# A change to a kernel

A Trainium2 kernel in raw Bass for eight cores. Each change is traced through the code before it is run; then its result is given, and at the end why.

## The inputs

From the reference program:

~~~python
kernel_name = 'mk_macaron_d1_jaxref_r2_fcdcc5'
_drawn_inputs = setup_inputs
def setup_inputs(seed: int=0):
    np.random.seed(seed)
    _w = jnp.asarray
    def _L0_attn_setup():
        import jax, jax.numpy as jnp
        import numpy as np
        import math
        B, T, D, H = (2, 1024, 512, 16)
        DH = D // H
        def _rope_tensor(t, dh):
            pos = jnp.arange(t, dtype=jnp.float32)
            angles = pos[:, None] / 10000.0 ** (jnp.arange(0, dh, 2, dtype=jnp.float32) / dh)
            rope = jnp.stack([jnp.cos(angles), jnp.sin(angles)], axis=-1).reshape(t, dh)
            return rope
        def _rotate(x):
            return jnp.stack([-x[..., 1::2], x[..., 0::2]], axis=-1).reshape(x.shape)
        key = jax.random.key(seed)
        k1, k2, k3 = jax.random.split(key, 3)
        x = jax.random.normal(k1, (B, T, D), dtype=jnp.float32)
        Wqkv = jax.random.normal(k2, (3 * D, D), dtype=jnp.float32) * 0.02
        bqkv = jnp.zeros((3 * D,), dtype=jnp.float32)
        Wproj = jax.random.normal(k3, (D, D), dtype=jnp.float32) * 0.02
        bproj = jnp.zeros((D,), dtype=jnp.float32)
        return {'x': x, 'Wqkv': Wqkv, 'bqkv': bqkv, 'Wproj': Wproj, 'bproj': bproj}
    _L0_attn_in = _L0_attn_setup()
    def _L0_ffn_setup():
        import jax, jax.numpy as jnp
        import numpy as np
        D_MODEL = 512
        M = 64
        INNER = 16
        key = jax.random.key(seed)
        ks = jax.random.split(key, 9)
        def init(k, shape, fan_in):
            bound = 1.0 / np.sqrt(fan_in)
            return jax.random.uniform(k, shape, jnp.float32, -bound, bound)
        x = jax.random.normal(ks[0], (16, 2048, D_MODEL), dtype=jnp.float32)
        Win = init(ks[1], (D_MODEL, M), D_MODEL)
        bin_ = init(ks[2], (M,), D_MODEL)
        W1 = init(ks[3], (M, INNER), 1)
        b1 = init(ks[4], (M, INNER), 1)
        W2 = init(ks[5], (M, INNER), INNER)
        b2 = init(ks[6], (M,), INNER)
        Wout = init(ks[7], (M, D_MODEL), M)
        bout = init(ks[8], (D_MODEL,), M)
        return {'x': x, 'Win': Win, 'bin_': bin_, 'W1': W1, 'b1': b1, 'W2': W2, 'b2': b2, 'Wout': Wout, 'bout': bout}
    _L0_ffn_in = _L0_ffn_setup()
    _d = {'L0_attn_x': _L0_attn_in['x'], 'L0_attn_Wqkv': _L0_attn_in['Wqkv'], 'L0_attn_bqkv': _L0_attn_in['bqkv'], 'L0_attn_Wproj': _L0_attn_in['Wproj'], 'L0_attn_bproj': _L0_attn_in['bproj'], 'L0_ffn_Win': _L0_ffn_in['Win'], 'L0_ffn_bin_': _L0_ffn_in['bin_'], 'L0_ffn_W1': _L0_ffn_in['W1'], 'L0_ffn_b1': _L0_ffn_in['b1'], 'L0_ffn_W2': _L0_ffn_in['W2'], 'L0_ffn_b2': _L0_ffn_in['b2'], 'L0_ffn_Wout': _L0_ffn_in['Wout'], 'L0_ffn_bout': _L0_ffn_in['bout']}
    _x0 = _d['L0_attn_x']
    _d['L0_attn_x'] = jax.random.normal(jax.random.fold_in(jax.random.key(seed), 1), (4, 2048, 512), dtype=_x0.dtype)
    del _x0
    return _d
def setup_inputs(seed=0):
    import zlib
    import numpy as np
    out = dict(_drawn_inputs(seed))
    spreads = {'L0_attn_bqkv': (0.0, 0.1), 'L0_attn_bproj': (0.0, 0.1)}
    factors = {'L0_ffn_bin_': 8.0}
    for name, (base, spread) in spreads.items():
        noise = np.random.default_rng([zlib.crc32(name.encode()), seed]).standard_normal(out[name].shape)
        drawn = base * np.exp(spread * noise) if base else spread * noise
        out[name] = jnp.asarray(drawn.astype(out[name].dtype))
    for name, factor in factors.items():
        out[name] = (out[name] * factor).astype(out[name].dtype)
    return out
~~~

## The kernel

This version passes the check below. Parts that the changes do not touch are left out, as marked.

~~~python
from contextlib import ExitStack
import numpy as np
import concourse.bass as bass
from concourse import mybir
F32 = mybir.dt.float32
F32R = mybir.dt.float32r
BF16 = mybir.dt.bfloat16
ALU = mybir.AluOpType
ACT = mybir.ActivationFunctionType
AX_X = mybir.AxisListType.X
P = 128
B, S, D, H = 4, 2048, 512, 16
DH = D // H
CORES = 8
PARTNERS = CORES // B
M, INNER = 64, 16
KC = D // P
GT = 4
GTOK = GT * P
# ... lines 20 to 24 left out
NE = M * INNER // P
# ... lines 26 to 34 left out
TURNED = [(j, half) for j in range(GT) for half in range(2) if half == 1 or j in OWN_TILES]
# ... lines 36 to 39 left out
T_USES = [("turn", n, kc) for n in range(2) for kc in range(KC)]
F_USES = [("s",)] + [("hidden", j) for j in range(NE)] + [("inner",)] + [("ffn", j) for j in range(GT)]
Q_USES = [("qkv", j, n) for j in range(GT) for n in range(2) if n > 0 or j in OWN_TILES] + [
    ("qkv", j, 2) for j in range(GT)]
WISH = (6, 6, 0, 6, 0)
class FirstClock:
# ... lines 46 to 49 left out
        self.banks = {k: [0.0, 0.0] for k in "tfqr"}
        self.uses = dict.fromkeys("tfqr", 0)
        self.done = {}
    def hold(self, engine, ready, time):
        self.now[engine] = max(self.now[engine], ready) + time
        return self.now[engine] + self.HOP
    def bank(self, kind):
        return {"turn": "t", "qkv": "q", "turn_qk": "r"}.get(kind, "f")
    def needs(self, g, x):
        kind, *n = x
        at = {"s": [(g, *T_USES[KC - 1])], "hidden": [(g, "s")], "inner": [(g, "hidden", NE - 1)],
              "ffn": [(g, "inner"), (g - 1, "stats", 1)],
              "qkv": [(g, *T_USES[-1])]}.get(kind, [])
        if kind == "stats":
            at = [(g, "ffn", GT - 1)] if n == [1] else [(g - 2, "norm", 1)]
        elif kind == "norm":
            at = [(g, "stats", *n), (g - 1, "turn", n[0], KC - 1)]
        elif kind == "turn":
            at = [(g, "norm", n[0]), (g - 1, *(Q_USES[-1] if n[0] == 1 else F_USES[0]))]
        elif kind == "qkv" and n[1] < 2:
            at = at + [(g - 1, "rope", n[0])]
        elif kind == "rope":
            at = [(g, "qkv", n[0], 1)]
        elif kind == "turn_qk":
            at = [(g, "rope", TURNED[n[0]][0])]
        ready = max([self.done.get(y, 1e9) for y in at if y[0] >= 0], default=0.0)
# ... lines 76 to 81 left out
    def take(self, g, x):
        kind, *n = x
        if kind in self.TENSOR:
            b = self.bank(kind)
            slot = self.uses[b] % 2
            done = self.hold("pe", self.start(g, x), self.TENSOR[kind])
            self.uses[b] += 1
            if kind in ("turn", "s", "turn_qk", "hidden", "inner"):
                done = self.hold("act", done, 0.5)
            if kind not in ("hidden", "inner"):
                done = self.hold("dve", done, 1.2 if kind == "ffn" else 0.6)
            self.banks[b][slot] = done
        elif kind == "stats":
            done = self.hold("dve", self.needs(g, x), 3.6 if n == [0] else 1.6)
        elif kind == "norm":
            done = self.hold("dve", self.hold("act", self.needs(g, x), 0.4), 2.2)
        else:
            own = n[0] in OWN_TILES
            done = self.hold("dve", self.hold("pool", self.needs(g, x), 4.9 if own else 2.5), 1.1 if own else 0.6)
        self.done[g, *x] = done
def first_steps():
    clock, out = FirstClock(), []
# ... lines 104 to 119 left out
def norms_and_projections(nc, sem, small, ps, w, x_in_all, x_mid, pairs, q_t, k_t, v_all):
    steps = first_steps()
# ... lines 122 to 128 left out
    with ExitStack() as ctx:
        def sb(n, shape, dt=F32):
            return ctx.enter_context(nc.sbuf_tensor("f_" + n, shape, dt))
# ... lines 132 to 151 left out
        bias_in, masks_in, win_high, win_low = sem("bias_in"), sem("masks_in"), sem("win_high"), sem("win_low")
# ... lines 153 to 165 left out
        q_done, q_free, v_out = sem("q_done"), sem("q_free"), sem("v_out")
# ... lines 167 to 175 left out
        def wait_f_bank(eng, g, n):
            m = n - F_BANKS
            owner = f_owner[m]
            nth = f_nth[m] - (f_per[owner] if m < 0 else 0)
            eng.wait_ge(f_free[owner], g * f_per[owner] + (SLOT_CREDIT + nth))
# ... lines 181 to 183 left out
        def slot_of(g):
            return g // 2, g % 2
        def sync_part(sp, load_first_operands, load_early_operands):
# ... lines 187 to 240 left out
            def store_x(g):
                _, slot = slot_of(g)
                wait_f_taken(sp, g, ("ffn", GT - 1))
                rows = bass.ds(g * GTOK // PARTNERS, GTOK // PARTNERS)
# ... lines 245 to 288 left out
        def tensor_part(pe, beside):
# ... lines 290 to 294 left out
            def turn(g, n, kc):
# ... lines 296 to 299 left out
                for j in range(GT):
                    mm = pe.transpose(ps_t[:, use % 2, P * j:P * j + P], xn[:, n, j, P * kc:P * kc + P], ident[:, :])
                mm.then_inc(t_done, 1)
            def inputs(g):
# ... lines 304 to 307 left out
                for kc in range(KC):
                    for w_part, x_part in SPLITS:
                        mm = pe.matmul(ps_f[:, use % 2, :], win[:, w_part, kc, :], xt[:, 0, x_part, kc, :],
                                       start=kc == 0 and (w_part, x_part) == SPLITS[0],
                                       stop=kc == KC - 1 and (w_part, x_part) == SPLITS[-1])
                mm.then_inc(f_done, 1)
# ... lines 314 to 321 left out
            def inner_out(g):
# ... lines 323 to 326 left out
                for j in range(NE):
                    lane = slice(DH * (j % 4), DH * (j % 4) + DH)
                    mm = pe.matmul(ps_f[lane, use % 2, :], w2[:, j, :], hid[:, j, :], start=j < 4, stop=j >= NE - 4)
                mm.then_inc(f_done, 1)
# ... lines 331 to 337 left out
            def project(g, j, n):
# ... lines 339 to 343 left out
                for kc in range(KC):
                    for x_part, w_part in SPLITS:
                        mm = pe.matmul(ps_q[:, use % 2, :], xt[:, 1, x_part, kc, P * j:P * j + P],
# ... lines 347 to 349 left out
                mm.then_inc(q_done, 1)
            def turn_heads(g, h):
# ... lines 352 to 355 left out
                for hg in range(NHG):
                    mm = pe.transpose(ps_r[:, h % 2, P * hg:P * hg + P],
                                      turned_in[:, tile % TURNED_SLOTS, D * half + P * hg:D * half + P * hg + P],
                                      ident[:, :])
                mm.then_inc(r_done, 1)
# ... lines 361 to 423 left out
        def vector_part(dve, beside):
# ... lines 425 to 514 left out
            for n, (g, (kind, *x)) in enumerate(steps):
# ... lines 516 to 526 left out
        def heads_stored(eng, groups):
            for slot in range(PARTS_SLOTS):
                eng.wait_ge(qk_out[slot], QK_OUT_CREDIT + groups * parts_uses * 32)
        def values_stored(eng, groups):
            eng.wait_ge(v_out, V_OUT_CREDIT + 16 * groups)
# ... lines 532 to 542 left out
        def stored(eng, groups=KG):
            heads_stored(eng, groups)
            eng.wait_ge(v_out, V_OUT_CREDIT + 16 * groups)
            for slot in range(2):
                eng.wait_ge(x_out[slot], 16 * (groups // 2))
        return {"steps": steps, "sync": sync_part, "gpsimd": gpsimd_part, "tensor": tensor_part, "scalar": scalar_part,
# ... lines 549 to 555 stand in the diff
SUM_LAG = 2
PAIR = 2
NARROW = ("pv", "sum", "den")
BESIDE_COST = 0.7
ROW_SLOTS = 8
ONES_ROWS = 2
MAX_ROWS = 3 * DH + ONES_ROWS
# ... lines 563 to 566 left out
FTOK = FT * P
# ... lines 568 to 587 left out
def chunk_width(g, r, c):
    return PARTNERS * P * ((GT * g + r) % PARTNERS + 1) if c == chunks_of(g, r) - 1 else GTOK
# ... lines 590 to 593 left out
    for hg, g in UNITS:
# ... lines 595 to 598 left out
    hg, g, h, r, c = x[1:]
    return r == GT - 1 and c == chunks_of(g, r) - 1
def main_steps():
    pairs = [(hg, g, t) for hg, g in UNITS for t in tiles_of(g) if t % PAIR == 0]
    out = []
    for n in range(len(pairs) + 1):
        if n < len(pairs):
            hg, g, first = pairs[n]
            for t in range(first, first + PAIR):
                out += [("st", hg, g, t, h) for h in range(HG)]
                out += [("cut", hg, g, t)] if triangular(g, t) else []
                out += [("add", hg, g, t) for some in sum_groups(g) if t in some[1:]]
        if n > 0:
# ... lines 612 to 620 left out
            if last:
                out.append(("take", hg, g))
# ... lines 623 to 625 left out
def tensor_time(step):
    whole = {"st": 0.23, "pv": 0.88, "den": 0.86, "sum": 0.86}.get(step[0], 0.0)
    return whole * (GTOK - first_query(*step[2:4])) / GTOK if whole else 0.0
def attention(nc, sem, steps, before, consts, ps, w, pairs, q_t, k_t, v_all, yt_all, memory):
    count, nth = {}, {}
    for x in steps:
        kind = adder(*x[1:3]) if x[0] == "add" else {"chunk": "top", "rows": "top"}.get(x[0])
        for k in (x[0], kind):
# ... lines 634 to 640 stand in the diff
    groups = [(x[1], x[2], x[3]) for x in steps if x[0] == "sum"]
    group_order = sorted(groups, key=lambda x: tile_at[x])
    slot_of_group = {x: n % SUM_SLOTS for n, x in enumerate(group_order)}
    assert groups == group_order
    unit_at = {u: n for n, u in enumerate(UNITS)}
    row_order = [x[1:] for x in steps if x[0] == "negate"]
    row_slot = {x: n % ROW_SLOTS for n, x in enumerate(row_order)}
    den_first, den_last, sums_before = {}, {}, {}
    n_sums = 0
    for x in steps:
# ... lines 651 to 654 left out
        elif x[0] == "take":
            sums_before[x] = n_sums
    q_sb, k_sb, v_sb, probs, sums, y_den = (memory[n] for n in ("q_sb", "k_sb", "v_sb", "probs", "sums", "y_den"))
# ... lines 658 to 663 left out
    scored, max_free, rows_taken = sem("scored"), sem("max_free"), sem("rows_taken")
    negated, high_done, high_back, rows_ready = sem("negated"), sem("high_done"), sem("high_back"), sem("rows_ready")
    st_done, exp_done, sums_used = sem("st_done"), sem("exp_done"), sem("sums_used")
# ... lines 667 to 674 left out
    def wait_probs(eng, hg, g, t):
        if triangular(g, t):
            eng.wait_ge(cut_done, nth["cut", hg, g, t])
        else:
            eng.wait_ge(exp_done, nth["st", hg, g, t, HG - 1])
    def cut(pool, zero, hg, g, t):
        c0 = first_query(g, t)
        pool.wait_ge(exp_done, nth["st", hg, g, t, HG - 1])
        block = probs[:, tile_at[hg, g, t] % PROB_SLOTS, :, c0:c0 + P]
        pool.affine_select(block, block, [[0, HG], [1, P]], ALU.is_ge, zero, base=0, channel_multiplier=-1)\
            .then_inc(cut_done, 1)
    def wait_adds(eng, hg, g, t):
        eng.wait_ge(adds_done[adder(hg, g)], nth[adder(hg, g), hg, g, t])
    def add_through(x):
        some = next(s for s in sum_groups(x[1]) if x[2] in s)
        return x[0], x[1], max(x[2], some[1])
    def main_done(eng, hg):
        last = (hg, QG - 1, tiles_of(QG - 1)[-1])
        eng.wait_ge(st_done, nth["st", *last, HG - 1])
        eng.wait_ge(tile_used, tile_at[last] + 1)
    def divided(g, first):
        return [x[2:] for x in steps if x[:2] == ("divide", NHG - 1)].index((g, first)) + 1
# ... lines 697 to 702 stand in the diff
    def load_qk(sp, hg, g, pieces=1, piece=0, landed=None):
        a = hg % 2
        for tile, source, parts, n_tok in ((k_sb[a], k_t, (0, 1, 0), S // QG), (q_sb[a], q_t, (0, 0, 1), GTOK)):
            width = n_tok // pieces
            at = g * n_tok + piece * width
            for n, part in enumerate(parts):
                src = source[hg, part, :, bass.ds(at, width)]
                sp.dma_start(tile[n:3 * DH:3, :, at:at + width].bitcast(F32),
# ... lines 711 to 749 left out
        for hg, g in UNITS:
# ... lines 751 to 769 left out
    def add(eng, hg, g, t):
        x = (hg, g, t)
        first = group_of[x]
        some = next(s for s in sum_groups(g) if t in s)
        c0 = first_query(g, t)
        out = sums[:, slot_of_group[first], :, c0:]
        if t == some[1]:
            n = groups.index(first)
# ... lines 778 to 780 left out
            source = probs[:, tile_at[hg, g, t - 1] % PROB_SLOTS, :, c0:]
# ... lines 782 to 785 left out
        eng.tensor_tensor(out, source, probs[:, tile_at[x] % PROB_SLOTS, :, c0:], ALU.add)\
           .then_inc(adds_done[adder(hg, g)], 1)
    def divide(eng, hg, g, first):
        n = unit_at[hg, g]
        end = next(e for f, e in pieces_of(hg) if f == first)
        eng.wait_ge(inverted, nth["invert", hg, g, end - 1])
        eng.wait_ge(y_taken, nth["take", hg, g])
# ... lines 793 to 802 stand in the diff
            if h == 0 and r == 0 and c == 0:
                pe.wait_ge(qk_early_in, 6 * 16)
        elif h == 0 and c == 0 and (r == 0 or early_rows(hg, g, r - 1)):
# ... lines 806 to 824 stand in the diff
        n, a = nth["st", hg, g, t, h] - 1, hg % 2
        if n == 0:
            before["banks_free"](pe)
        if t == 0 and h == 0 and (hg, g) in ROWS_SET:
            pe.wait_ge(ones_set, ROWS_SET[hg, g])
# ... lines 830 to 839 stand in the diff
    def products(pe, hg, g, t):
        x, a = (hg, g, t), hg % 2
        if t == 0:
            for half in range(g + 1):
                pe.wait_ge(v_in[a][half], (hg // 2 + 1) * 16)
            if unit_at[hg, g] > 0:
                of = UNITS[unit_at[hg, g] - 1]
                pe.wait_ge(y_taken, nth["take", *of])
        wait_probs(pe, hg, g, t)
        c0 = first_query(g, t)
        for h in range(HG):
            lane = slice(DH * h, DH * h + DH)
            mm = pe.matmul(ps[lane, Y_BANK, c0:GTOK], v_sb[a][:, t, lane], probs[:, tile_at[x] % PROB_SLOTS, h, c0:GTOK],
                           start=t == 0, stop=t == tiles_of(g)[-1])
        if x in group_of:
            mm.then_inc(tile_used, 1)
    def denominators(pe, kind, hg, g, t):
        x = (hg, g, t)
        c0 = first_query(g, t)
        if kind == "sum":
            some = next(s for s in sum_groups(g) if t in s)
            wait_adds(pe, hg, g, some[-1])
            source = sums[:, slot_of_group[x], :, :]
        else:
            source = probs[:, tile_at[x] % PROB_SLOTS, :, :]
        step = (kind, hg, g, t)
        if step == den_first[hg, g] and unit_at[hg, g] > 0:
            of = UNITS[unit_at[hg, g] - 1]
            pe.wait_ge(inverted, nth["invert", *of, GT - 1])
        for h in range(HG):
            mm = pe.matmul(ps[DH * h:DH * h + DH, DEN_BANK, c0:GTOK], ones[:, :], source[:, h, c0:GTOK],
                           start=step == den_first[hg, g], stop=step == den_last[hg, g])
        mm.then_inc(sums_used if kind == "sum" else tile_used, 1)
    def tensor_step(pe, kind, *x):
        if kind == "chunk":
            chunk(pe, *x)
        elif kind == "rows":
            rows(pe, *x)
        elif kind == "st":
# ... lines 879 to 881 left out
        elif kind in ("sum", "den"):
            denominators(pe, kind, *x)
    def scalar_step(act, kind, *x):
        if kind == "rows":
            hg, g, h = x
# ... lines 887 to 893 stand in the diff
            if h == 0 and tile >= PROB_SLOTS:
                earlier = tiles[tile - PROB_SLOTS]
                act.wait_ge(tile_used, tile - PROB_SLOTS + 1)
                if earlier in group_of:
                    wait_adds(act, *add_through(earlier))
            c0 = first_query(g, t)
            if n == 0:
# ... lines 901 to 907 stand in the diff
            n = unit_at[x]
            act.wait_ge(tile_used, tile_at[hg, g, tiles_of(g)[-1]] + 1)
            if n >= 2:
                act.wait_ge(y_out[n % 2], 16 * (n // 2))
            act.copy(y_den[:, n % 2, 0, :], ps[:, Y_BANK, :]).then_inc(y_taken, 1)
    def vector_step(dve, kind, *x):
        if kind == "chunk":
            hg, g, h, r, c = x
# ... lines 916 to 922 stand in the diff
                    before["masks_ready"](dve)
                mask = masks_bf[:, :, :].rearrange("p a k -> p (a k)")
                dve.tensor_tensor_reduce(scores, scores, mask[:, GTOK - width:GTOK], 1.0, MASK,
                                         ALU.add, ALU.max, largest).then_inc(max_free, 1)
            else:
                dve.tensor_reduce(largest, scores, AX_X, ALU.max).then_inc(max_free, 1)
        elif kind == "negate":
            hg, g, h = x
            slot = row_slot[x]
            dve.wait_ge(max_free, nth["chunk", hg, g, h, GT - 1, chunks_of(g, GT - 1) - 1])
# ... lines 933 to 936 left out
        elif kind == "high":
            slot = row_slot[x]
            dve.wait_ge(negated, nth["negate", *x] * (GT // PARTNERS))
            dve.tensor_reduce(neg_parts[:, slot, :, 0].bitcast(F32R), halves[:, slot, :, 0:1], AX_X, ALU.max)\
               .then_inc(high_done, 1)
        elif kind == "back":
            slot = row_slot[x]
            dve.wait_ge(high_done, nth["high", *x])
            dve.tensor_reduce(halves[:, slot, :, 1], neg_parts[:, slot, :, 0:1], AX_X, ALU.max, negate=True)\
               .then_inc(high_back, 1)
        elif kind == "low":
            slot = row_slot[x]
            dve.wait_ge(high_back, nth["back", *x])
            dve.tensor_reduce(neg_parts[:, slot, :, 1], halves[:, slot, :, :], AX_X, ALU.add)\
               .then_inc(rows_ready, 1)
        elif kind == "invert":
            hg, g, r = x
            n = unit_at[hg, g]
            if r == 0:
                dve.wait_ge(tile_used, tile_at[hg, g, tiles_of(g)[-1]] + 1)
                dve.wait_ge(sums_used, sums_before["take", hg, g])
# ... lines 958 to 960 left out
            dve.reciprocal(y_den[:, n % 2, 1, some], ps[:, DEN_BANK, some]).then_inc(inverted, 1)
    return {"sync": sync_part, "load_first_operands": load_first_operands,
            "load_early_operands": load_early_operands, "load_first_pairs": load_first_pairs, "gpsimd_start": gpsimd_start,
            "add": add, "cut": cut, "divide": divide, "tensor_step": tensor_step,
# ... lines 965 to 967 left out
            "exp_done": exp_done, "unit_at": unit_at,
            "exps": count["st"], "y_taken": y_taken, "takes": count["take"],
            "inverted": inverted, "inverses": count["invert"]}
FINAL_TENSOR_TIME = {"early": 1.95, "proj": 0.65, "turn": 0.22, "inputs": 1.3, "hidden": 0.11, "inner": 0.92, "out": 0.87}
EARLY_FROM = GT // FT
FINAL_STAT_TICKS = 2 * FT + 1
ROWS_OF, TURNED_OF = (0, 0, 0, 1), (0, 1, 0, 2)
# ... lines 975 to 988 left out
LOAD_AT, BESIDE_AT, BESIDE_PACE = (KG - 1, "qkv", 0, 1), (KG - 1, "qkv", 2, 1), 2.0
LEAD, PACE, SLACK, TOGETHER, FLUSH = 64, 1.0, 0.0, 0.3, 1.0
LOAD_EARLY_AT = (KG - 1, "turn_qk", 0)
class Clock:
    LOADED = 14.5
    RELOADED = 10.0
    HOP = {"pe": 0.28, "act": 0.16, "dve": 0.15, "pool": 0.15}
    FREED = 20.0
    LANDED = {(0, 1, 0): 8.0, (0, 1, 1): 28.0}
    SWITCH = 0.11
# ... lines 999 to 1010 stand in the diff
        start = max(self.now[engine], ready)
        self.now[engine] = start + time
        return start + time + self.HOP[engine]
    def matmul(self, kind, ready, time):
        switch = self.SWITCH if self.narrow != (kind in NARROW) else 0.0
        self.narrow = kind in NARROW
        return self.hold("pe", ready, time + switch)
# ... lines 1018 to 1023 stand in the diff
        kind = x[0]
# ... lines 1025 to 1031 stand in the diff
        if kind == "last_split":
            return self.done.get(("divide", NHG - 1, x[1] // EARLY_FROM, FT * (x[1] % EARLY_FROM)), 1e9)
        if kind == "norm":
            if x[1] >= EARLY_FROM and ("take", *UNITS[-1]) not in self.done:
                return 1e9
            n = had_before(ROWS_OF, x[1])
            return self.at("stats", x[1]) if n is None or ("turn", n, KC - 1) in self.done else 1e9
# ... lines 1039 to 1048 stand in the diff
            ready = max(self.at("st", hg, g, t, HG - 1), self.at("cut", hg, g, t))
            if t == 0:
                ready = max(ready, self.now["act"] if UNITS.index((hg, g)) else 0.0)
            return ready
        if kind == "sum":
            some = next(s for s in sum_groups(x[2]) if x[3] in s)
            return self.at("add", x[1], x[2], some[-1])
        if kind == "den":
# ... lines 1057 to 1062 stand in the diff
            elif kind == "proj":
                needs = [("last_split", f), ("early", f, x[2]) if f >= EARLY_FROM else ("bias", f)]
            elif kind == "turn":
                needs = [("norm", f)]
            elif kind == "inputs":
# ... lines 1068 to 1075 left out
            if n is not None and kind in ("turn", "inputs", "hidden", "inner"):
                needs.append({"turn": ("inputs", n), "inputs": ("hidden", n, NE - 1), "hidden": ("inner", n),
                              "inner": ("out", n, FT - 1)}[kind])
            ready = max([ready] + [self.done.get(y, 1e9) for y in needs])
            return ready
        return None
    def take(self, x):
        kind = x[0]
# ... lines 1084 to 1113 stand in the diff
            slot = self.slot_of[hg, g, t]
            self.slots[slot] = max(self.slots[slot], done)
        elif kind == "add":
            hg, g, t = x[1:]
            some = next(s for s in sum_groups(g) if t in s)
            if t == some[1]:
                self.group_slot = self.groups % SUM_SLOTS
                self.groups += 1
                self.done["slot", hg, g, some[0]] = self.group_slot
            ready = max(self.at("st", hg, g, t, HG - 1), self.at("cut", hg, g, t), self.sum_slots[self.done["slot", hg, g, some[0]]])
            columns = HG * (GTOK - first_query(g, t))
            if adder(hg, g) == "vector":
                done = self.hold("dve", ready, 0.1 + columns / 960.0)
            else:
                done = self.hold("pool", ready, 0.1 + columns / 456.0)
            for tile in (t, t - 1):
                self.slots[self.slot_of[hg, g, tile]] = max(self.slots[self.slot_of[hg, g, tile]], done)
        elif kind in ("pv", "sum", "den"):
# ... lines 1132 to 1135 left out
            else:
                slot = self.slot_of[x[1:]]
                self.slots[slot] = max(self.slots[slot], done)
        elif kind == "take":
            done = self.hold("act", self.now["pe"] + self.HOP["pe"], 0.48)
        elif kind == "invert":
            done = self.hold("dve", self.at("take", *x[1:3]) - 0.48, 0.9)
        elif kind == "divide":
            end = next(e for f, e in pieces_of(x[1]) if f == x[3])
            last = x[1] == NHG - 1
            done = self.hold("dve" if last else "pool", self.at("invert", *x[1:3], end - 1), 0.35 if last else 1.25)
        elif kind == "w_proj":
            done = self.hold("pool", self.hold("act", 0.0, 0.48), 1.25)
        elif kind == "split":
            done = self.hold("pool", self.hold("act", 0.0, 0.48), 1.25)
        elif kind == "last_split":
            f = x[1]
            ready = self.at("divide", NHG - 1, f // EARLY_FROM, FT * (f % EARLY_FROM))
            done = self.hold("dve", self.hold("act", ready, 0.27), 0.35)
        elif kind == "bias":
            done = self.hold("pool", 0.0, 2.5)
        elif kind == "stats":
            done = self.hold("dve", self.at("proj", x[1], FT - 1), 1.8)
        elif kind == "norm":
            done = self.hold("dve", self.hold("act", self.at("stats", x[1]), 0.3), 1.9)
# ... lines 1161 to 1166 stand in the diff
            if kind in ("turn", "inputs"):
                done = self.hold("dve", self.hold("act", pe, 0.27), 0.33)
            else:
# ... lines 1170 to 1177 stand in the diff
    at = main.index(("take", 0, 0)) + 1
    main[at:at] = [("w_proj", kc) for kc in range(KC)]
    finals = ["final%d" % f for f in range(FG)]
    streams = {"small": [], "rows": [], "top": chunk_steps(), "main": main, "early": []}
    for f in range(FG):
# ... lines 1183 to 1186 left out
    n_chunks = len(streams["top"])
    whole = sum(tensor_time(x) for x in main)
    out, done, chunks = [], 0.0, 0
    def emit(name):
        nonlocal done, chunks
        x = streams[name].pop(0)
        clock.take(x)
        out.append(x)
        done += tensor_time(x)
        if x[0] == "chunk":
# ... lines 1197 to 1199 left out
            if last_chunk(x):
                streams["small"] += [(kind, *x[1:4]) for kind in ("negate", "high", "back", "low")]
        elif x[0] == "low":
            streams["rows"].append(("rows", *x[1:]))
    def open_to(name):
# ... lines 1205 to 1207 left out
        if name in finals or name == "early":
            second = x[1] if x[0] == "split" else x[1] >= EARLY_FROM
            opened = ("divide", NHG - 1, 0, FT) if second else ("take", NHG - 2, QG - 1)
            if opened not in clock.done or (streams["top"] or streams["rows"]) and x[0] in FINAL_TENSOR_TIME:
                return None
        ready = clock.ready(x)
        return -1.0 if ready is None else ready if ready < 1e8 else None
    while any(streams.values()):
        ready = {n: r for n in streams if n != "small" and (r := open_to(n)) is not None}
# ... lines 1217 to 1222 left out
        now = clock.now["pe"]
# ... lines 1224 to 1228 left out
        emit(able[0] if able else min(ready, key=lambda n: ready[n]))
    return out
def beside_first(first, steps):
    at = next(n for n, (g, x) in enumerate(first) if (g, *x) == BESIDE_AT)
    early = steps[:next(n for n, x in enumerate(steps) if x[0] == "st")]
    beside, taken = {}, 0
    for n in range(at, len(first)):
        end = min(len(early), int((n - at + 1) * BESIDE_PACE))
        beside[n] = early[taken:end]
        taken = end
    return beside, steps[taken:]
def projection_and_last(nc, sem, att, steps, consts, ps, w, x_mid, yt_all, y_den, memory, out):
    others = ("bias", "split", "last_split", "w_proj", "stats", "norm")
    steps = [x for x in steps if x[0] in others or x[0] in FINAL_TENSOR_TIME]
    count, nth = {}, {}
    for x in steps:
        count[x[0]] = count.get(x[0], 0) + 1
        nth[x] = count[x[0]]
    by_act = ("hidden", "inner")
    uses = [x for x in steps if x[0] in FINAL_TENSOR_TIME]
    use_at = {x: n + 1 for n, x in enumerate(uses)}
    taken_at = {x: sum((y[0] in by_act) == (x[0] in by_act) for y in uses[:i + 1]) for i, x in enumerate(uses)}
    bank_of, before = {}, {}
    last_in, turn_of = {}, {}
    for x in uses:
        banks = final_banks(x)
        bank_of[x] = banks[turn_of.get(banks, 0) % len(banks)]
# ... lines 1256 to 1262 stand in the diff
    stats, mean_var, var_eps, std, rstd = (consts[n] for n in ("stats", "mean_var", "var_eps", "std", "rstd"))
    w_proj, w_stage, bias = (memory[n] for n in ("w_proj", "w_stage", "bias"))
    y_high, y_low, x_sb, xn, xt, hid, s_parts, inner = (memory[n] for n in (
        "y_high", "y_low", "x", "xn", "xt", "hid", "s_parts", "inner"))
    w_in, w_high, w_low = sem("l_w_in"), sem("l_w_high"), sem("l_w_low")
# ... lines 1268 to 1276 left out
        eng.wait_ge(taken[x[0] in by_act], taken_at[x])
# ... lines 1278 to 1291 left out
    def load_x(sp, n):
        sp.dma_start(x_sb[n][:, :, :], x_mid[bass.ds(n * GTOK, GTOK), :].rearrange("(j p) d -> p j d", p=P))\
# ... lines 1294 to 1308 left out
    def gpsimd_step(pool, kind, *x):
# ... lines 1310 to 1314 left out
        elif kind == "split":
            n, hg = x
            pool.wait_ge(split_high, nth["split", n, hg])
# ... lines 1318 to 1328 left out
    def tensor_step(pe, kind, *x):
# ... lines 1330 to 1335 left out
        if step == behind_main:
            pe.wait_ge(att["exp_done"], att["exps"])
# ... lines 1338 to 1342 left out
        bank = ps[:, bank_of[step], :]
        if kind in ("early", "proj"):
# ... lines 1345 to 1347 left out
            for hg in some:
                if j == 0 and hg == NHG - 1:
                    pe.wait_ge(last_split_low, nth["last_split", f])
                elif j == 0:
                    pe.wait_ge(split_low, nth["split", n, hg])
                for y_part, w_part in SPLITS:
                    mm = pe.matmul(bank[:, :], (y_high, y_low)[y_part][n][:, hg, P * tile:P * tile + P],
                                   w_proj[:, w_part, hg, :], start=hg == some[0] and (y_part, w_part) == SPLITS[0],
                                   stop=hg == some[-1] and (y_part, w_part) == SPLITS[-1])
        elif kind == "turn":
# ... lines 1358 to 1360 left out
            for j in range(FT):
                mm = pe.transpose(bank[:, P * j:P * j + P], xn[ROWS_OF[f]][:, j, P * kc:P * kc + P], ident[:, :])
        elif kind == "inputs":
            taken_from(pe, ("turn", f, KC - 1))
            for kc in range(KC):
                for w_part, x_part in SPLITS:
                    mm = pe.matmul(bank[:, 0:FTOK], win[:, w_part, kc, :], xt[TURNED_OF[f]][:, x_part, kc, :],
                                   start=kc == 0 and (w_part, x_part) == SPLITS[0],
                                   stop=kc == KC - 1 and (w_part, x_part) == SPLITS[-1])
        elif kind == "hidden":
# ... lines 1371 to 1373 left out
            mm = pe.matmul(bank[:, 0:FTOK], sel[:, j, :], s_parts[TURNED_OF[f]][:, :], start=True, stop=True)
        elif kind == "inner":
            taken_from(pe, ("hidden", f, NE - 1))
            for j in range(NE):
                lane = slice(DH * (j % 4), DH * (j % 4) + DH)
                mm = pe.matmul(ps[lane, bank_of[step], 0:FTOK], w2[:, j, :], hid[ROWS_OF[f]][:, j, :], start=j < 4,
                               stop=j >= NE - 4)
        elif kind == "out":
# ... lines 1382 to 1384 left out
            mm = pe.matmul(bank[:, :], inner[TURNED_OF[f]][:, P * j:P * j + P], w_out[:, :], start=True, stop=True)
        mm.then_inc(used, 1)
    def scalar_step(act, kind, *x):
# ... lines 1388 to 1408 left out
        elif kind == "turn":
# ... lines 1410 to 1416 left out
            act.copy(xt[TURNED_OF[f]][:, 0, kc, :], ps[:, bank_of[step], 0:FTOK]).then_inc(turned_high, 1)
# ... lines 1418 to 1438 left out
    def vector_step(dve, kind, *x):
# ... lines 1440 to 1444 left out
        if kind in ("early", "proj"):
# ... lines 1446 to 1450 left out
            else:
                dve.wait_ge(x_biased, FT * (nth["bias", f] - 1) + j + 1)
            dve.tensor_tensor(x_sb[n][:, tile, :], ps[:, bank_of[step], :], x_sb[n][:, tile, :], ALU.add)\
               .then_inc(taken[False], 1)
        elif kind == "last_split":
            some = columns(f)
            dve.wait_ge(last_split_high, nth["last_split", f])
# ... lines 1458 to 1487 left out
        elif kind == "turn":
            kc = x[1]
            dve.wait_ge(turned_high, nth[step])
# ... lines 1491 to 1493 left out
        elif kind == "inputs":
            dve.wait_ge(s_high, nth[step])
# ... lines 1496 to 1505 left out
def macaron_block(nc, x, w, out):
# ... lines 1507 to 1512 left out
    with ExitStack() as ctx:
        def sem(name):
            return ctx.enter_context(nc.semaphore(name))
        def tensors(stack, **shapes):
            return {n: stack.enter_context(nc.sbuf_tensor("s_" + n, shape, dt)) for n, (shape, dt) in shapes.items()}
# ... lines 1518 to 1524 left out
        ps = ctx.enter_context(nc.psum_tensor("ps", [P, 8, GTOK], F32))
        first = norms_and_projections(nc, sem, consts, ps, w, x, x_mid, pairs, q_t, k_t, v_all)
# ... lines 1527 to 1550 left out
        steps = all_steps()
        att = attention(nc, sem, steps, first, consts, ps, w, pairs, q_t, k_t, v_all, yt_all, memory)
        last = projection_and_last(nc, sem, att, steps, consts, ps, w, x_mid, yt_all, memory["y_den"], late, out)
# ... lines 1554 to 1631 left out
    both = np.stack([own, other], 1)
# ... lines 1633 to 1666 left out
    for core in range(CORES):
# ... lines 1668 to 1677 left out
~~~

## The check

Each version is built for the chip and then run in the instruction-level simulator with its race detector on. The run must end, and the outputs must be finite and agree with the reference within bounds. A version can fail by a data race, a semaphore race, a deadlock, NaN or inf, wrong values, a read of memory that it has not written, or a refusal by the build. The simulator fills memory that was never written with NaN and refuses most reads of bytes that still belong to an earlier tile.

## Change 1, to the kernel above

~~~diff
--- before.py
+++ after.py
@@ -549,7 +549,7 @@
                 "vector": vector_part, "projected": projected, "normalised": normalised, "rotated": rotated,
                 "values_stored": values_stored, "heads_stored": heads_stored, "masks_ready": masks_ready,
                 "banks_free": banks_free, "stored": stored, "pairs_stored": pairs_stored}
-M_BANKS, ST_BANKS = (0, 1, 2), (3, 4, 5)
+SCORE_BANKS, LAST_BANKS = (0, 1, 2, 3, 4, 5), (3, 4, 5)
 Y_BANK, DEN_BANK = 6, 7
 PROB_SLOTS, SUM_SLOTS = 4, 2
 QUAD = 2
@@ -634,7 +634,7 @@
             if k:
                 count[k] = count.get(k, 0) + 1
                 nth[k, *x[1:]] = count[k]
-    top_kind = [x for x in steps if x[0] in ("chunk", "rows")]
+    bank_of, user_before = score_banks(steps)
     tiles = [(x[1], x[2], x[3]) for x in steps if x[0] == "pv"]
     tile_at = {x: n for n, x in enumerate(tiles)}
     group_of = {(hg, g, t): (hg, g, some[0]) for hg, g in UNITS for some in sum_groups(g) for t in some}
@@ -697,6 +697,7 @@
     def max_banks_free(eng):
         eng.wait_ge(max_free, count["chunk"])
         eng.wait_ge(rows_taken, count["rows"])
+        eng.wait_ge(exp_done, max(nth[x] for x in steps if x[0] == "st" and bank_of[x] not in LAST_BANKS))
     def y_stored(eng, hg, g):
         n = unit_at[hg, g]
         eng.wait_ge(y_out[n % 2], 16 * (n // 2 + 1))
@@ -793,10 +794,10 @@
         y = y_den[:, n % 2, 0, P * first:P * end]
         eng.tensor_tensor(y, y, y_den[:, n % 2, 1, P * first:P * end], ALU.mult)\
            .then_inc(last_y_done if hg == NHG - 1 else y_done, 1)
-    def wait_max_bank(pe, n):
-        if n >= len(M_BANKS):
-            user = top_kind[n - len(M_BANKS)]
-            pe.wait_ge(max_free if user[0] == "chunk" else rows_taken, nth[user])
+    def wait_bank(pe, *x):
+        user = user_before[x]
+        if user:
+            pe.wait_ge({"chunk": max_free, "rows": rows_taken, "st": exp_done}[user[0]], nth[user])
     def chunk(pe, hg, g, h, r, c):
         n, a = nth["top", hg, g, h, r, c] - 1, hg % 2
         if early_rows(hg, g, r):
@@ -806,19 +807,18 @@
             operand_wait(pe, hg, g)
         if n == 0:
             before["normalised"](pe)
-        wait_max_bank(pe, n)
+        wait_bank(pe, "chunk", hg, g, h, r, c)
         width = chunk_width(g, r, c)
-        bank = ps[:, M_BANKS[n % len(M_BANKS)], :]
+        bank = ps[:, bank_of["chunk", hg, g, h, r, c], :]
         row = GTOK * g + P * r
         mm = pe.matmul(bank[:, 0:width], q_sb[a][0:3 * DH, h, row:row + P],
                        k_sb[a][0:3 * DH, h, GTOK * c:GTOK * c + width], start=True, stop=True)
         mm.then_inc(scored, 1)
     def rows(pe, hg, g, h):
-        n = nth["top", hg, g, h] - 1
-        wait_max_bank(pe, n)
+        wait_bank(pe, "rows", hg, g, h)
         pe.wait_ge(rows_ready, nth["low", hg, g, h])
         for r in range(GT):
-            mm = pe.transpose(ps[0:ONES_ROWS, M_BANKS[n % len(M_BANKS)], P * r:P * r + P],
+            mm = pe.transpose(ps[0:ONES_ROWS, bank_of["rows", hg, g, h], P * r:P * r + P],
                               neg_parts[:, row_slot[hg, g, h], r, :], ident[:, :])
         mm.then_inc(scored, 1)
     def scores_t(pe, hg, g, t, h):
@@ -830,10 +830,9 @@
             pe.wait_ge(pairs_in[hg % 2], 2 * 16)
         if t == 0:
             pe.wait_ge(rows_taken, nth["rows", hg, g, h])
-        if n >= len(ST_BANKS):
-            pe.wait_ge(exp_done, n - len(ST_BANKS) + 1)
+        wait_bank(pe, "st", hg, g, t, h)
         c0 = first_query(g, t)
-        out = ps[:, ST_BANKS[n % len(ST_BANKS)], :]
+        out = ps[:, bank_of["st", hg, g, t, h], :]
         mm = pe.matmul(out[:, c0:GTOK], k_sb[a][:, h, P * t:P * t + P], q_sb[a][:, h, GTOK * g + c0:GTOK * g + GTOK],
                        start=True, stop=True)
         mm.then_inc(st_done, 1)
@@ -887,7 +886,7 @@
             n = nth["top", hg, g, h] - 1
             act.wait_ge(scored, n + 1)
             act.copy(q_sb[hg % 2][3 * DH:MAX_ROWS, h, GTOK * g:GTOK * g + GTOK],
-                     ps[0:ONES_ROWS, M_BANKS[n % len(M_BANKS)], :]).then_inc(rows_taken, 1)
+                     ps[0:ONES_ROWS, bank_of["rows", hg, g, h], :]).then_inc(rows_taken, 1)
         elif kind == "st":
             hg, g, t, h = x
             n, tile = nth["st", hg, g, t, h] - 1, tile_at[hg, g, t]
@@ -901,7 +900,7 @@
                 before["projected"](act)
                 before["rotated"](act)
             act.wait_ge(st_done, n + 1)
-            act.activation(probs[:, tile % PROB_SLOTS, h, c0:GTOK], ps[:, ST_BANKS[n % len(ST_BANKS)], c0:GTOK], ACT.Exp)\
+            act.activation(probs[:, tile % PROB_SLOTS, h, c0:GTOK], ps[:, bank_of["st", hg, g, t, h], c0:GTOK], ACT.Exp)\
                .then_inc(exp_done, 1)
         elif kind == "take":
             hg, g = x
@@ -916,7 +915,7 @@
             n = nth["top", *x] - 1
             dve.wait_ge(scored, n + 1)
             width = chunk_width(g, r, c)
-            scores = ps[:, M_BANKS[n % len(M_BANKS)], 0:width]
+            scores = ps[:, bank_of["chunk", hg, g, h, r, c], 0:width]
             largest = chunk_max[:, row_slot[hg, g, h], r, c:c + 1]
             if c == chunks_of(g, r) - 1:
                 if n == 0:
@@ -999,12 +998,12 @@
     def __init__(self):
         self.now = dict.fromkeys(("pe", "act", "dve", "pool"), 0.0)
         self.done = {}
-        self.max_banks = [0.0] * len(M_BANKS)
-        self.st_banks = [0.0] * len(ST_BANKS)
+        self.banks, self.users = [0.0] * len(SCORE_BANKS), [None] * len(SCORE_BANKS)
+        self.bank_of, self.user_before, self.last_stage = {}, {}, False
         self.slots = [0.0] * PROB_SLOTS
         self.sum_slots = [0.0] * SUM_SLOTS
         self.final_banks, self.final_uses = {}, {}
-        self.tops = self.sts = self.tiles = self.groups = 0
+        self.tiles = self.groups = 0
         self.slot_of = {}
         self.narrow = False
     def hold(self, engine, ready, time):
@@ -1018,6 +1017,12 @@
     def final_bank(self, x):
         banks = final_banks(x)
         return banks[self.final_uses.get(banks, 0) % len(banks)]
+    def free_bank(self):
+        return min(LAST_BANKS if self.last_stage else SCORE_BANKS, key=lambda b: self.banks[b])
+    def use_bank(self, x):
+        b = self.free_bank()
+        self.bank_of[x], self.user_before[x], self.users[b] = b, self.users[b], x
+        return b
     def at(self, *step):
         return self.done.get(step, 0.0)
     def ready(self, x):
@@ -1025,7 +1030,7 @@
         if kind == "split":
             return self.done.get(("take", NHG - 2, QG - 1), 1e9) + self.RELOADED
         if kind == "chunk":
-            ready = max(self.max_banks[self.tops % len(M_BANKS)], self.LANDED.get((*x[1:3], x[4] * 2 // GT), 0.0))
+            ready = max(self.banks[self.free_bank()], self.LANDED.get((*x[1:3], x[4] * 2 // GT), 0.0))
             if x[1] >= 2:
                 ready = max(ready, self.done.get(("take", x[1] - 2, QG - 1), 1e9) + self.LOADED)
             return ready
@@ -1039,10 +1044,10 @@
         if kind == "stats":
             return self.at("proj", x[1], FT - 1)
         if kind == "rows":
-            return max(self.max_banks[self.tops % len(M_BANKS)], self.at("low", *x[1:]))
+            return max(self.banks[self.free_bank()], self.at("low", *x[1:]))
         if kind == "st":
             hg, g, t, h = x[1:]
-            ready = self.st_banks[self.sts % len(ST_BANKS)]
+            ready = self.banks[self.free_bank()]
             return max(ready, self.done.get(("rows", hg, g, h), 1e9), self.FREED) if t == 0 else ready
         if kind == "pv":
             hg, g, t = x[1:]
@@ -1057,6 +1062,8 @@
             return self.at("cut", *x[1:])
         if kind in FINAL_TENSOR_TIME:
             ready = self.final_banks.get(self.final_bank(x), 0.0)
+            if not self.last_stage:
+                ready = max(b for n, b in enumerate(self.banks) if n not in LAST_BANKS)
             f = x[1]
             if kind == "early":
                 needs = [("split", f // EARLY_FROM, NHG - 2), ("bias", f)]
@@ -1084,30 +1091,28 @@
         done = None
         if kind == "chunk":
             width = chunk_width(*x[2:3], *x[4:6])
-            n, ready = self.tops % len(M_BANKS), self.ready(x)
-            self.tops += 1
+            ready = self.ready(x)
+            n = self.use_bank(x)
             pe = self.matmul(kind, ready, 0.015 + width / 2370.0 + (BESIDE_COST if self.now["pe"] < self.FREED else 0.0))
-            done = self.max_banks[n] = self.hold("dve", pe, 0.07 + width / 967.0)
+            done = self.banks[n] = self.hold("dve", pe, 0.07 + width / 967.0)
         elif kind in ("negate", "high", "back", "low"):
             of = {"high": "negate", "back": "high", "low": "back"}.get(kind)
             done = self.hold("dve", self.at(of, *x[1:]), 0.2 if kind == "negate" else 0.1)
         elif kind == "rows":
-            n = self.tops % len(M_BANKS)
             ready = self.ready(x)
-            self.tops += 1
+            n = self.use_bank(x)
             pe = self.matmul(kind, ready, 0.45)
-            done = self.max_banks[n] = self.hold("act", pe, 0.5)
+            done = self.banks[n] = self.hold("act", pe, 0.5)
         elif kind == "st":
             hg, g, t, h = x[1:]
             width = GTOK - first_query(g, t)
-            n = self.sts % len(ST_BANKS)
             ready = self.ready(x)
-            self.sts += 1
+            n = self.use_bank(x)
             pe = self.matmul(kind, ready, 0.015 + width / 2370.0)
             if h == 0:
                 self.slot_of[x[1:4]] = self.tiles % PROB_SLOTS
                 self.tiles += 1
-            done = self.st_banks[n] = self.hold("act", max(pe, self.slots[self.slot_of[x[1:4]]]), 0.05 + width / 1200.0)
+            done = self.banks[n] = self.hold("act", max(pe, self.slots[self.slot_of[x[1:4]]]), 0.05 + width / 1200.0)
         elif kind == "cut":
             hg, g, t = x[1:]
             done = self.hold("pool", self.at("st", hg, g, t, HG - 1), 0.65)
@@ -1161,6 +1166,7 @@
         elif kind in FINAL_TENSOR_TIME:
             bank = self.final_bank(x)
             ready = self.ready(x)
+            self.last_stage = True
             banks = final_banks(x)
             self.final_uses[banks] = self.final_uses.get(banks, 0) + 1
             pe = self.matmul(kind, ready, FINAL_TENSOR_TIME[kind])
@@ -1170,8 +1176,11 @@
                 done = self.hold("act" if kind in ("hidden", "inner") else "dve", pe, 0.35 if kind == "hidden" else 0.6)
             self.final_banks[bank] = done
         self.done[x] = done
-    def ready_for_bank(self, x):
-        return self.max_banks[(self.tops - 1) % len(M_BANKS)]
+def score_banks(steps):
+    clock = Clock()
+    for x in steps:
+        clock.take(x)
+    return clock.bank_of, clock.user_before
 def all_steps():
     clock = Clock()
     main = main_steps()
@@ -1256,7 +1265,7 @@
         turn_of[banks] = turn_of.get(banks, 0) + 1
         before[x] = last_in.get(bank_of[x])
         last_in[bank_of[x]] = x
-    behind_main = next(x for x in uses if bank_of[x] > M_BANKS[-1])
+    behind_main = next(x for x in uses if bank_of[x] >= LAST_BANKS[0])
     behind_inverses = next(x for x in uses if bank_of[x] == DEN_BANK)
     ident, sel, win, b_in, w1, b1, w2, b2, w_out = (consts[n] for n in (
         "ident", "sel", "win", "b_in", "w1", "b1", "w2", "b2", "w_out"))
~~~

### Trace

1. The diff, in order.
   - Constants: `M_BANKS` (0,1,2) and `ST_BANKS` (3,4,5) become `SCORE_BANKS` 0 to 5 and `LAST_BANKS` (3,4,5).
   - `attention`: `top_kind` goes; `bank_of, user_before = score_banks(steps)` comes.
   - `max_banks_free` gains a wait on `exp_done`.
   - `wait_max_bank` becomes `wait_bank`, used by `chunk`, `rows` and `scores_t`; three PSUM writers and three readers take `bank_of[...]`.
   - `Clock`: one `banks` list of six, `users`, `last_stage`, `free_bank`, `use_bank`; `ready` and `take` follow.
   - `ready_for_bank` is removed and `score_banks` added.
   - `behind_main` tests `>= LAST_BANKS[0]`.

2. Does the replay in `score_banks` give one consistent map? It makes a fresh `Clock` and calls `take` on every step of the finished list. `use_bank` writes `bank_of[x]` under the full step tuple. All emitters (`tensor_step`, `scalar_step`, `vector_step`) look up the same dictionary, so writer and reader of one step name one bank whatever the clock's times are. Even a replay that differed from the planning clock would change only speed, provided the bank limits hold.

3. Keys. `use_bank(x)` uses x = ("chunk", hg, g, h, r, c), ("rows", hg, g, h), ("st", hg, g, t, h). `chunk` reads `bank_of["chunk", hg, g, h, r, c]`, `rows` reads `bank_of["rows", hg, g, h]`, and `scores_t` reads `bank_of["st", hg, g, t, h]`. `wait_bank(pe, "st", hg, g, t, h)` packs the same tuple. Every key exists.

4. The wait's numbers. `user_before[x]` is the previous step on that bank. `nth[user]` is filled by `for k in (x[0], kind)`: `nth[k, *x[1:]]`, hence `nth["chunk", ...]`, `nth["rows", ...]` and `nth["st", ...]` count each kind alone. `max_free` is incremented once per chunk by either vector reduction, `rows_taken` once per rows copy, and `exp_done` once per st activation. The semaphores match those kinds. Vector and scalar queues are strict FIFO by the Trainium skill's PSUM page, and each semaphore has one engine raising it, so a value of nth means that step has finished its read.

5. First trips. All six banks start at 0.0, and `min` takes the first: chunk 0 gets bank 0 with user None, so no wait inside attention. Chunk 1 gets bank 1, and so on through bank 5. Formerly early chunks touched only banks 0 to 2; now early chunks touch banks 3, 4 and 5 while the first stage is still running.

6. Who else holds banks 3 to 5 then? `beside_first` places all steps before the first "st" beside the projections, starting at `BESIDE_AT = (KG - 1, "qkv", 2, 1)`. The first stage uses `ps_t`, `ps_f`, `ps_q` and `ps_r`, each indexed `use % 2` or, for `ps_r`, `h % 2`: two banks per kind, though `F_BANKS` may differ. `ps` has eight banks, so four pairs fill it. The first st has its own guard: `if n == 0: before["banks_free"](pe)`, where n is the st count. Chunk 0 only does `before["normalised"](pe)`.

7. What does that guard cover? By its name, `normalised` waits until the norm work is over, which frees the transposes and FFN banks `ps_t` and `ps_f`. At BESIDE_AT the projection `("qkv", 3, 1)`, the n = 2 values and some `turn_qk` steps are still to come, so `ps_q` and `ps_r` are live. `turn_heads` writes `ps_r[:, h % 2, ...]` and `project` writes `ps_q[:, use % 2, :]`, and they need four banks that the early chunks do not take. With chunks on banks 0, 1 and 2 there would be five others, and `banks_free` stands in front of the first st on banks 3 to 5. That is exactly why st waits for it. The definition of the four views lies in lines left out.

8. Are banks 3 to 5 really in use then? Live at that time are two `ps_q` banks and two `ps_r` banks. If they avoid 0 to 2, they are four of 3 to 7, so at least two of banks 3, 4 and 5 are `ps_q` or `ps_r` banks. The earlier version put chunks on 0 to 2 behind `normalised` alone, and passed, so those three banks are outside `ps_q` and `ps_r` or already released by then. Could a released bank explain it the other way? `turn_qk` and the value projections run after BESIDE_AT on both slots of their pairs, so a `ps_q` or `ps_r` bank among 0 to 2 would have collided.

9. Does the new clock keep early chunks off 3 to 5? `free_bank` returns `min(... SCORE_BANKS, key=lambda b: self.banks[b])`; initial values are all 0.0 and nothing initialises 3 to 5 to `FREED`. The constant `FREED = 20.0` enters only `ready` for st at t == 0 and the `BESIDE_COST` term. After chunk 0, bank 0 holds a positive time, so chunk 1 takes bank 1, chunk 2 bank 2, chunk 3 bank 3, chunk 4 bank 4, chunk 5 bank 5. The early list surely has more than three chunks: one g = 0 unit has HG × 4 rows before its first st.

10. Is there any wait in front of chunk 3? In `chunk`: `early_rows` branch with `qk_early_in`, or `operand_wait`; then `if n == 0: before["normalised"](pe)`; then `wait_bank`, with user None, so nothing. The operand waits tell that q and k of early tokens arrived in SBUF. They say nothing of the last group's `ps_q` or `ps_r` banks being read. `early_rows` exists precisely because the operands come before the first stage ends.

11. The failure then. Tensor matmuls are in order, so, if bank 3 is one of the `ps_q` or `ps_r` banks, chunk 3 overwrites it while a vector, scalar or other reader of the first stage may still be reading it: a tensor write against an engine read in one bank with no ordering semaphore. `project` and `turn_heads` waits only protect their own reuse; a later projection could also overwrite a chunk's scores before vector reduces them, with no wait on `max_free`.

12. The last stage. `last_stage` is set at the first final step's `take`; afterwards st uses only 3 to 5. `max_banks_free` waits for all chunks, all rows and the last st off `LAST_BANKS`. The max is over st steps that precede any final step, so no cycle arises; were the list empty, `max` would raise, but `free_bank` spreads st over all six banks. Banks 3 to 5 stay behind `behind_main` waiting for all exps; chunks there are covered once `max_banks_free` has passed ahead of them.

13. Deadlock between st and chunk: each `user_before` is earlier in the common order, so waits point backwards.

14. Forecast: the steady rotation and the end close through `wait_bank` and `max_banks_free`. The start does not: chunks 3 to 5 enter banks guarded formerly by `banks_free` with no such wait. A race on PSUM between the first stage and the early chunks is to be met first; wrong values would come behind it. The residual doubt is the hidden bank layout.

Verdict before the run: it fails with a data race (chance of passing: 14 in 100).

### Result

The version failed with a data race.

~~~text
PsumBankConflict: PSUM bank conflict (core 0): PE WRITE(ps) and the earlier DVE READ(ps) both use PSUM bank 4, partitions 0-31, and nothing orders them: the earlier instruction is DVE instruction #269 and engine PE is only synchronized with DVE instructions through #268.
Prior Instruction I-6506 : DVE TensorTensor wait:S[bias_in]>=16 out=[dt.float32@f_qkv_set+3584:[[6144, 128], [1, 512]]] in=[dt.float32@ps_set+2048:[[4096, 128], [1, 512]], dt.float32@f_bias_set+512:[[1536, 128], [1, 512]]] op=AluOpType.add  update:S[q_free]++1
Current Instruction I-1646 :  PE Matmult out=[dt.float32@ps_set+2048:[[4096, 128], [1, 512]]] in=[dt.float32r@s_k0_set:[[8192, 96], [1, 512]], dt.float32r@s_q0_set+384:[[4096, 96], [1, 128]]] start_tensor_calc=True stop_tensor_calc=True tile_size=(128, 128) tile_position=(0, 0)  update:S[scored]++1
~~~

## Trying a fix

Steps 9 to 11 found it. The message's PE Matmult, which raises `scored`, is an early chunk in bank 4, and the DVE add that raises `q_free` (#269) is still reading there; PE is synchronized only through #268. Chunks before the first `st` need banks 0 to 2.

~~~diff
--- before.py
+++ after.py
@@ -550,5 +550,5 @@
                 "values_stored": values_stored, "heads_stored": heads_stored, "masks_ready": masks_ready,
                 "banks_free": banks_free, "stored": stored, "pairs_stored": pairs_stored}
-SCORE_BANKS, LAST_BANKS = (0, 1, 2, 3, 4, 5), (3, 4, 5)
+SCORE_BANKS, EARLY_BANKS, LAST_BANKS = (0, 1, 2, 3, 4, 5), (0, 1, 2), (3, 4, 5)
 Y_BANK, DEN_BANK = 6, 7
 PROB_SLOTS, SUM_SLOTS = 4, 2
@@ -1001,4 +1001,5 @@
         self.banks, self.users = [0.0] * len(SCORE_BANKS), [None] * len(SCORE_BANKS)
         self.bank_of, self.user_before, self.last_stage = {}, {}, False
+        self.first_freed = False
         self.slots = [0.0] * PROB_SLOTS
         self.sum_slots = [0.0] * SUM_SLOTS
@@ -1019,5 +1020,6 @@
         return banks[self.final_uses.get(banks, 0) % len(banks)]
     def free_bank(self):
-        return min(LAST_BANKS if self.last_stage else SCORE_BANKS, key=lambda b: self.banks[b])
+        some = LAST_BANKS if self.last_stage else SCORE_BANKS if self.first_freed else EARLY_BANKS
+        return min(some, key=lambda b: self.banks[b])
     def use_bank(self, x):
         b = self.free_bank()
@@ -1113,4 +1115,5 @@
                 self.slot_of[x[1:4]] = self.tiles % PROB_SLOTS
                 self.tiles += 1
+            self.first_freed = True
             done = self.banks[n] = self.hold("act", max(pe, self.slots[self.slot_of[x[1:4]]]), 0.05 + width / 1200.0)
         elif kind == "cut":
~~~

Everything up to and including the first `st` stays on banks 0 to 2, behind `normalised`. The tensor engine passes `banks_free` at that `st`, so its later writes to banks 3 to 5 are ordered. Putting that wait before early chunks could deadlock on projections not yet issued. Planning and replay set the flag at the same step. The new order of steps may expose a hidden slot or end-stage fault, the main remaining doubt. Chance of passing: 85 in 100.

The patched version passed the check.

The run confirms that the race is gone and no other check fires; the patched version was not run on a chip. The patch cures the fault. It gives up banks 3 to 5 for early chunks, and for the first `st`, which could have them behind `banks_free`. What that call waits for is left out. "Is still reading there" says too much: the message shows only that nothing orders the read first.

## Why change 1 failed

The rule comes from the PSUM page: accesses by two engines to one bank and quadrant must be ordered by a semaphore. `user_before` knows only attention's own users, so at a first use `wait_bank` waits for none of the first stage's readers. Before the change `M_BANKS` kept chunks on 0 to 2, and `banks_free` stood before the first `st` on 3 to 5.

A run on the chip could go wrong too (none was made): the Trainium skill's PSUM page says a TensorE write and a VectorE read of one bank and quadrant at once raise a collision error and corrupt reads.

The trace in hindsight. The forecast was right. Steps 9 to 11 decided it. Two steps say more than the code does, without changing the verdict. Step 9 puts HG × 4 rows before the first st, but `scores_t` makes that st wait only for head 0's rows step; head 0's four row tiles already give more than three chunks. Step 6 says that all steps before the first st are placed beside the projections, but `beside_first` takes them only at the pace of `BESIDE_PACE` per first-stage step and returns the rest. Step 11 took chunk 3 and bank 3 as its example; the report is of bank 4. Step 7 rested on the name `normalised` and on a left-out step order, and steps 6 to 8 inferred the bank layout of left-out views. The result settles that bank 4 holds a projection whose read by the vector engine nothing orders before the chunk's write; it does not settle the other banks. Step 11's second hazard, a later projection overwriting chunk scores, rests on left-out `project` lines; the patched version keeps early chunks off banks 3 to 5, so it lacks that hazard there.

To carry over. When a change lets one stage choose from a wider set of PSUM banks, check the first use of each new bank against the stage that held it before, because a per-bank user map that starts at None orders nothing across stages.
